# A change to a kernel

A Trainium2 kernel in raw Bass. Each change is traced through the code before it is run; then its result is given, and at the end why.

## The inputs

From the reference program:

~~~python
kernel_name = 'mk_cond_resid_d2_seqx_r4_1a746b'
_drawn_inputs = setup_inputs
def setup_inputs(seed: int=0):
    np.random.seed(seed)
    _w = jnp.asarray
    def _rec_inputs():
        import jax
        import jax.numpy as jnp
        _rk = jax.random.key(seed)
        x = -7.109e-05 + 0.9999 * jax.random.normal(jax.random.fold_in(_rk, 1), (32, 64, 512), jnp.float32)
        _lenS = 64 - jax.random.randint(jax.random.fold_in(_rk, 7), (32,), 0, max(1, 64 // 4) + 1, jnp.int32)
        _lenS2 = 64 - jax.random.randint(jax.random.fold_in(_rk, 8), (32,), 0, max(1, 64 // 4) + 1, jnp.int32)
        itok_B_1_198 = jax.random.randint(jax.random.fold_in(_rk, 11), (32,), 1, 199, jnp.int32)
        itok_B_0_6 = jax.random.randint(jax.random.fold_in(_rk, 12), (32,), 0, 7, jnp.int32)
        return (x, itok_B_1_198, itok_B_0_6)
    x, itok_B_1_198, itok_B_0_6 = _rec_inputs()
    def _L0_cond_setup():
        import jax, jax.numpy as jnp
        import numpy as np
        B, C, T = (128, 64, 512)
        S, D = (200, 64)
        key = jax.random.key(seed)
        k1, k2, k3 = jax.random.split(key, 3)
        x = jax.random.normal(k1, (B, C, T), dtype=jnp.float32)
        conditions = jax.random.randint(k2, (B,), 0, S, dtype=jnp.int64)
        weights = jax.random.normal(k3, (S, C, D), dtype=jnp.float32) / jnp.sqrt(jnp.float32(C))
        return {'x': x, 'conditions': conditions, 'weights': weights}
    _L0_cond_all = _L0_cond_setup()
    _L0_cond_in = {k: v for k, v in _L0_cond_all.items() if k in ('weights',)}
    del _L0_cond_all
    def _L1_cond_setup():
        import jax, jax.numpy as jnp
        import numpy as np
        B, T, D_IN, D_OUT = (16, 512, 512, 512)
        N_ADAPTERS, RANK = (8, 16)
        key = jax.random.key(seed)
        k_x, k_w, k_a, k_b, k_s, k_idx = jax.random.split(key, 6)
        x = jax.random.normal(k_x, (B, T, D_IN), dtype=jnp.float32)
        W = jax.random.normal(k_w, (D_OUT, D_IN), dtype=jnp.float32) * (1.0 / np.sqrt(D_IN))
        A = jax.random.normal(k_a, (N_ADAPTERS, RANK, D_IN), dtype=jnp.float32) * 0.02
        Bm = jax.random.normal(k_b, (N_ADAPTERS, D_OUT, RANK), dtype=jnp.float32) * 0.02
        scalings = jnp.ones((N_ADAPTERS,), dtype=jnp.float32)
        adapter_idx = jax.random.randint(k_idx, (B,), 0, N_ADAPTERS, dtype=jnp.int32)
        return {'x': x, 'W': W, 'A': A, 'Bm': Bm, 'scalings': scalings, 'adapter_idx': adapter_idx}
    _L1_cond_all = _L1_cond_setup()
    _L1_cond_in = {k: v for k, v in _L1_cond_all.items() if k in ('W', 'A', 'Bm', 'scalings')}
    del _L1_cond_all
    return {'x': x, 'itok_B_1_198': itok_B_1_198, 'itok_B_0_6': itok_B_0_6, 'L0_cond_weights': _L0_cond_in['weights'], 'L1_cond_W': _L1_cond_in['W'], 'L1_cond_A': _L1_cond_in['A'], 'L1_cond_Bm': _L1_cond_in['Bm'], 'L1_cond_scalings': _L1_cond_in['scalings']}
def setup_inputs(seed=0):
    import zlib
    import numpy as np
    out = dict(_drawn_inputs(seed))
    spreads = {'L1_cond_scalings': (1.0, 0.2)}
    factors = {}
    for name, (base, spread) in spreads.items():
        noise = np.random.default_rng([zlib.crc32(name.encode()), seed]).standard_normal(out[name].shape)
        drawn = base * np.exp(spread * noise) if base else spread * noise
        out[name] = jnp.asarray(drawn.astype(out[name].dtype))
    for name, factor in factors.items():
        out[name] = (out[name] * factor).astype(out[name].dtype)
    return out
~~~

## The kernel

This version passes the check below.

~~~python
from contextlib import ExitStack
import concourse.bass as bass
from concourse import mybir
def adapted_residual_kernel(nc, xt, heads, w0, head_a, head_b, head_c, head_d, w_late_t, a_t, b_t, out):
    fp32 = mybir.dt.float32
    fp32r = mybir.dt.float32r
    int32 = mybir.dt.int32
    ALU = mybir.AluOpType
    ACT = mybir.ActivationFunctionType
    ds = bass.ds
    EARLY = 3
    P, WIDTH = xt.shape[1:]
    TILES = xt.shape[0] + EARLY
    C = w0.shape[1]
    PER = P // C
    K = WIDTH // P
    ADAPTERS, RANK, OUT = b_t.shape
    AC = PER * RANK
    ROW = AC + OUT + AC
    HALF = (OUT + AC) // 2
    LATE = OUT - HALF
    BANK = 512
    GROUPS = 4
    XBUFS = 3
    BBUFS = 4
    WARM_UP = 8
    READ = 2
    LOW_V, LOW_B, LOW_U = 1, 2, 3
    PLAIN = 2
    AHEAD = 6
    FIRST = (AC, 0)
    A_BANK = (1, 0)
    A_AT = BANK - HALF
    Z_PARTS = (((BANK - HALF, 0, HALF), (0, HALF, OUT - HALF)),
               ((BANK - HALF + AC, 0, HALF - AC), (0, HALF - AC, HALF)))
    BANK_AT = (BANK - HALF, 0)
    HH, HL, LH = 0, 1, 2
    PRODUCTS = [(n, k) for n in (HH, LH, HL) for k in range(K)]
    LOW_X_LAST = [(n, k) for n in (HH, HL, LH) for k in range(K)]
    ROWS = (K - 1, *range(K // 2, K - 1), *range(0, K // 2))
    LOWER, UPPER = (0, K // 2), (K // 2, K)
    HEADS = (head_a, head_b, head_c, head_d)
    HEAD_AT = [sum(h.shape[1] for h in HEADS[:i]) for i in range(len(HEADS) + 1)]
    X_HALF = K // 2 * P
    W_AT = (HEAD_AT[0] + X_HALF, HEAD_AT[2])
    X_AT = ((HEAD_AT[0], HEAD_AT[2] + 2 * HALF), (HEAD_AT[1] + HALF, HEAD_AT[3]),
            (HEAD_AT[3] + X_HALF, HEAD_AT[3] + 2 * X_HALF))
    X1_STEP = X_AT[1][1] - X_AT[1][0]
    PIECES = (((0, HALF), LOWER), ((0, HALF), UPPER), ((HALF, OUT), UPPER), ((HALF, OUT), LOWER))
    DIAGONAL = ((1, 2 * P, HALF), (2, 0, P), (3, P, 2 * P), (1, HALF, 3 * P), (0, 3 * P, 4 * P))
    ADDED = (1, 3, 0, 5)
    BATCHES = ((0, 1), (1, 2)) + tuple((t, t + 2) for t in range(2, TILES, 2))
    BATCH_OF = [next(i for i, (a, b) in enumerate(BATCHES) if a <= t < b) for t in range(TILES)]
    ctx = ExitStack()
    with ctx:
        def sb(name, shape, dt):
            return ctx.enter_context(nc.sbuf_tensor(name, shape, dt))
        def ps(name, shape):
            return ctx.enter_context(nc.psum_tensor(name, shape, fp32))
        def sem(name):
            return ctx.enter_context(nc.semaphore(name))
        index_sb = sb("index_sb", [1, 2 * TILES * PER], int32)
        ident = sb("ident", [P, P], fp32)
        own_rank = sb("own_rank", [P, PER, RANK], fp32)
        group_sb = sb("group_sb", [P, GROUPS], fp32)
        warmed = sb("warmed", [1, 1], fp32)
        head = sb("head", [P, X_AT[1][0] + 2 * X1_STEP], fp32)
        w_late = sb("w_late", [P, K, LATE + AC], fp32)
        moving = sb("moving", [P, 2, K, ROW], fp32r)
        a_scales = sb("a_scales", [P, ADAPTERS * K * RANK + ADAPTERS], fp32)
        a_scaled = sb("a_scaled", [P, ADAPTERS, K * RANK], fp32)
        a_table = sb("a_table", [P, ADAPTERS, 2, K * RANK], fp32r)
        b_raw = sb("b_raw", [P, BBUFS, OUT], fp32)
        b_high = sb("b_high", [P, 2, OUT], fp32r)
        b_stack = sb("b_stack", [P, 2, OUT], fp32r)
        x_raw = sb("x_raw", [P, TILES - EARLY, WIDTH], fp32)
        x_high = sb("x_high", [P, XBUFS, WIDTH], fp32r)
        x_low = sb("x_low", [P, XBUFS, WIDTH], fp32r)
        w0_sb = sb("w0_sb", [P, TILES, P], fp32)
        w0_parts = sb("w0_parts", [P, TILES, 2, P], fp32r)
        low_rank = sb("low_rank", [P, 2, PER, RANK, GROUPS], fp32)
        own_low_rank = sb("own_low_rank", [P, PER, RANK], fp32)
        low_rank_parts = sb("low_rank_parts", [P, 2, PER, RANK, GROUPS], fp32r)
        v_high = sb("v_high", [P, 2, P], fp32r)
        v_rest = sb("v_rest", [P, P], fp32)
        v_stack = sb("v_stack", [P, 2, P], fp32r)
        z_high = sb("z_high", [P, 2, OUT], fp32r)
        z_low = sb("z_low", [P, 2, OUT], fp32r)
        z_plain = sb("z_plain", [P, PLAIN, OUT], fp32)
        out_sb = sb("out_sb", [P, TILES, OUT], fp32)
        z_ps = [ps(f"z_ps{i}", [P, 2, BANK]) for i in range(2)]
        out_ps = [ps(f"out_ps{i}", [P, OUT]) for i in range(2)]
        v_ps = [ps(f"v_ps{i}", [P, BANK]) for i in range(2)]
        index_loaded = sem("index_loaded")
        head_loaded = [sem(f"head_loaded{i}") for i in range(len(HEADS))]
        w_late_loaded = sem("w_late_loaded")
        x_loaded = [head_loaded[3]] + [sem(f"x_loaded{t}") for t in range(EARLY, TILES)]
        a_loaded = sem("a_loaded")
        b_loaded = [sem(f"b_loaded{i}") for i in range(BBUFS)]
        w0_loaded = [sem(f"w0_loaded{i}") for i in range(len(BATCHES))]
        ident_step = sem("ident_step")
        ident_ready = sem("ident_ready")
        own_rank_ready = sem("own_rank_ready")
        w0_preset = sem("w0_preset")
        w_diag = sem("w_diag")
        w_high_ready = sem("w_high_ready")
        w_low_ready = sem("w_low_ready")
        a_scaled_ready = sem("a_scaled_ready")
        a_high_ready = sem("a_high_ready")
        a_ready = sem("a_ready")
        raw_cols_ready = sem("raw_cols_ready")
        a_cols_ready = sem("a_cols_ready")
        b_high_ready = sem("b_high_ready")
        groups_ready = sem("groups_ready")
        b_stack_ready = sem("b_stack_ready")
        x_high_ready = sem("x_high_ready")
        x_low_ready = sem("x_low_ready")
        w0_high_ready = sem("w0_high_ready")
        w0_low_ready = sem("w0_low_ready")
        a_bank_done = sem("a_bank_done")
        w_bank_done = sem("w_bank_done")
        plain_bank_done = [sem(f"plain_bank_done{t}") for t in range(PLAIN)]
        plain_rank_ready = [sem(f"plain_rank_ready{t}") for t in range(PLAIN)]
        low_rank_ready = sem("low_rank_ready")
        rank_high_ready = sem("rank_high_ready")
        rank_parts_ready = sem("rank_parts_ready")
        v_rest_ready = sem("v_rest_ready")
        v_done = sem("v_done")
        v_high_ready = sem("v_high_ready")
        v_ready = sem("v_ready")
        z_plain_ready = [sem(f"z_plain_ready{t}") for t in range(PLAIN)]
        z_high_ready = [sem("z_high_a_ready"), sem("z_high_w_ready")]
        z_low_ready = [sem("z_low_a_ready"), sem("z_low_w_ready")]
        out_done = sem("out_done")
        out_ready = sem("out_ready")
        last_done = sem("last_done")
        last_ready = sem("last_ready")
        stored = sem("stored")
        a_raw = a_scales[:, 0:ADAPTERS * K * RANK].rearrange("p (a n) -> p a n", a=ADAPTERS)
        scale_sb = a_scales[:, ADAPTERS * K * RANK:]
        A_PART, W_PART = 0, 1
        def x_count(t):
            return {2: 1, 1: 2}.get(t, t)
        def x_block(t, k):
            at = X_AT[t][k // (K // 2)] + k % (K // 2) * P
            return head[:, at:at + P]
        def x_of(t):
            if t == 1:
                both = head[:, X_AT[1][0]:X_AT[1][0] + 2 * X1_STEP].rearrange("p (h n) -> p h n", h=2)
                return both[:, :, 0:X_HALF]
            return head[:, X_AT[t][0]:X_AT[t][0] + WIDTH] if t < EARLY else x_raw[:, t - EARLY, :]
        def x_part(parts, t):
            to = parts[:, t % XBUFS, :]
            return to.rearrange("p (h n) -> p h n", h=2) if t == 1 else to
        def w_rows(p):
            (c0, _), (k0, k1) = PIECES[p]
            if c0:
                return w_late[:, k0:k1, 0:LATE]
            return head[:, W_AT[p]:W_AT[p] + 2 * HALF].rearrange("p (k n) -> p k n", k=K // 2)
        def w_block(k, c0, c1):
            if c0 >= HALF:
                return w_late[:, k, c0 - HALF:c1 - HALF]
            at = W_AT[k // (K // 2)] + k % (K // 2) * HALF
            return head[:, at + c0:at + c1]
        block = ctx.enter_context(nc.Block())
        def read_indices(eng, kind, t, count, tiles):
            _, values = nc.values_load_multi_w_load_instructions(
                index_sb[0:1, PER * (TILES * kind + t):PER * (TILES * kind + t + tiles)], engines=(eng.engine,), min_val=0, max_val=count - 1)
            return [values[PER * i:PER * (i + 1)] for i in range(tiles)]
        def side(t):
            return 0 if t < PLAIN else t % 2
        def bank_of(t, part):
            return A_BANK[side(t)] if part == A_PART else 1 - A_BANK[side(t)]
        def z_part(t, part):
            bank = bank_of(t, part)
            at, col, n = Z_PARTS[side(t)][bank]
            return z_ps[t % 2][:, bank, at:at + n], col, n
        @block.sync
        def _(sync):
            def load_x(t):
                sync.dma_start(x_raw[:, t - EARLY, :], xt[t - EARLY]).then_inc(x_loaded[t - 2], 16)
            def load_b(which, t):
                if t >= BBUFS:
                    sync.wait_ge(b_stack_ready, t - BBUFS + 1)
                for s in range(PER):
                    sync.dma_start(b_raw[s * C:(s + 1) * C, t % BBUFS, :],
                                   b_t[ds(which[s], 1), :, :].rearrange("a r (g n) -> (a r) g n", g=1)
                                   .to_broadcast([RANK, GROUPS, OUT]),
                                   ).then_inc(b_loaded[t % BBUFS], 16)
            def store(t):
                sync.wait_ge(out_ready, t + 1)
                sync.dma_start(out[PER * t:PER * (t + 1), :, :].rearrange("s c l -> (s c) l"),
                               out_sb[:, t, :]).then_inc(stored, 16)
            sync.dma_start(index_sb[:], heads.rearrange("(a n) -> a n", a=1)).then_inc(index_loaded, 16)
            sync.dma_start(head[:, HEAD_AT[1]:HEAD_AT[2]], head_b).then_inc(head_loaded[1], 16)
            sync.dma_start(head[:, HEAD_AT[3]:HEAD_AT[4]], head_d).then_inc(head_loaded[3], 16)
            sync.dma_start(w_late[:, :, 0:LATE], w_late_t).then_inc(w_late_loaded, 16)
            sync.wait_ge(index_loaded, 16)
            which = read_indices(sync, 1, 0, ADAPTERS, 2 * READ)
            load_b(which[0], 0)
            load_b(which[1], 1)
            load_x(3)
            load_b(which[2], 2)
            load_x(4)
            load_b(which[3], 3)
            for t in range(4, TILES):
                if t % READ == 0:
                    which = read_indices(sync, 1, t, ADAPTERS, READ)
                if t > 4:
                    load_x(t)
                load_b(which[t % READ], t)
                if t >= AHEAD:
                    store(t - AHEAD)
            for t in range(TILES - AHEAD, TILES - 1):
                store(t)
            last = TILES - 1
            _, col, n = z_part(last, W_PART)
            sync.wait_ge(last_ready, 1)
            sync.dma_start(out[PER * last:, :, col:col + n].rearrange("s c l -> (s c) l"),
                           out_sb[:, last, col:col + n]).then_inc(stored, 16)
        @block.gpsimd
        def _(pool):
            nc.gpsimd.memset(ident[:], 0.0).then_inc(ident_step, 1)
            pool.wait_ge(ident_step, 1)
            nc.gpsimd.affine_select(out=ident[:], in_=ident[:], compare_op=ALU.not_equal, fill=1.0,
                                    base=0, pattern=[[-1, P]], channel_multiplier=1).then_inc(ident_ready, 1)
            def take_a(which, t):
                at = 0 if t % 2 and t > 1 else AC + OUT
                if t == 2:
                    pool.wait_ge(plain_bank_done[1], 1)
                if t >= PLAIN + 2:
                    pool.wait_ge(a_bank_done, t - 1 - PLAIN)
                for s in range(PER):
                    dst = moving[:, :, :, at + s * RANK:at + (s + 1) * RANK].rearrange("p h k r -> p (h k) r")
                    src = a_table[:, ds(which[s], 1), :, :].rearrange("p a h (k r) -> p (a h k) r", k=K)
                    nc.gpsimd.tensor_copy(dst, src.bitcast(fp32)).then_inc(a_cols_ready, 1)
            def add_w0(which, t):
                for s in range(PER):
                    pool.dma_start(w0_sb[s * C:(s + 1) * C, t, s * C:(s + 1) * C],
                                   w0[ds(which[s], 1), :, :].rearrange("a c d -> (a c) d"),
                                   accum_op=ALU.add).then_inc(w0_loaded[BATCH_OF[t]], 16)
            pool.wait_ge(index_loaded, 16)
            rows = read_indices(pool, 0, 0, w0.shape[0], 2 * READ)
            pool.wait_ge(w0_preset, 2)
            add_w0(rows[0], 0)
            add_w0(rows[1], 1)
            which = read_indices(pool, 1, 1, ADAPTERS, READ + 1)
            pool.wait_ge(a_ready, 1)
            take_a(which[0], 1)
            add_w0(rows[2], 2)
            add_w0(rows[3], 3)
            take_a(which[1], 2)
            take_a(which[2], 3)
            for t in range(4, TILES):
                if t % READ == 0:
                    rows = read_indices(pool, 0, t, w0.shape[0], READ)
                    which = read_indices(pool, 1, t, ADAPTERS, READ)
                    add_w0(rows[0], t)
                    if t + 1 < TILES:
                        add_w0(rows[1], t + 1)
                take_a(which[t % READ], t)
        @block.scalar
        def _(act):
            act.dma_start(head[:, HEAD_AT[0]:HEAD_AT[1]], head_a).then_inc(head_loaded[0], 16)
            act.dma_start(head[:, HEAD_AT[2]:HEAD_AT[3]], head_c).then_inc(head_loaded[2], 16)
            act.dma_start(a_scales[:], a_t).then_inc(a_loaded, 16)
            nc.scalar.activation(warmed[:], nc.const_aps.tensor(1.0, [1, 1], fp32), ACT.Copy)
            act.wait_ge(index_loaded, 16)
            first = read_indices(act, 1, 0, ADAPTERS, 1)
            def high_of_w(p):
                (c0, c1), (k0, k1) = PIECES[p]
                if p < 2:
                    act.wait_ge(head_loaded[0], 16)
                    act.wait_ge(head_loaded[p + 1], 16)
                else:
                    act.wait_ge(w_late_loaded, 16)
                if ADDED[p]:
                    act.wait_ge(w_diag, ADDED[p])
                nc.scalar.activation(moving[:, 0, k0:k1, AC + c0:AC + c1], w_rows(p),
                                     ACT.Copy).then_inc(w_high_ready, 1)
            def take_raw_a(t):
                at = LATE
                for s in range(PER):
                    dst = w_late[:, :, at + s * RANK:at + (s + 1) * RANK]
                    src = a_raw[:, ds(first[t][s], 1), :].rearrange("p a (k r) -> p (a k) r", k=K)
                    nc.scalar.activation(dst, src, ACT.Copy,
                                         scale=scale_sb[:, ds(first[t][s], 1)]).then_inc(raw_cols_ready, 1)
            def high_of_z(t, part):
                z, col, n = z_part(t, part)
                if part == A_PART:
                    act.wait_ge(low_rank_ready, t - PLAIN + 1)
                else:
                    act.wait_ge(w_bank_done, t + 1)
                if t >= PLAIN + 2:
                    act.wait_ge(out_done, t - 1)
                nc.scalar.activation(z_high[:, t % 2, col:col + n], z, ACT.Copy).then_inc(z_high_ready[part], 1)
            def take_z(t, part):
                z, col, n = z_part(t, part)
                if part == A_PART:
                    act.wait_ge(plain_rank_ready[t], 1)
                else:
                    act.wait_ge(w_bank_done, t + 1)
                nc.scalar.activation(z_plain[:, t, col:col + n], z, ACT.Copy).then_inc(z_plain_ready[t], 1)
            def high_of_b(t):
                act.wait_ge(b_loaded[t % BBUFS], 16 * PER * (t // BBUFS + 1))
                if t >= 2:
                    act.wait_ge(b_stack_ready, t - 1)
                nc.scalar.activation(b_high[:, t % 2, :], b_raw[:, t % BBUFS, :], ACT.Copy,
                                     scale=group_sb[:, LOW_B:LOW_B + 1]).then_inc(b_high_ready, 1)
            def high_of_x(t):
                if t == 1:
                    act.wait_ge(head_loaded[1], 16)
                    act.wait_ge(head_loaded[3], 16)
                else:
                    act.wait_ge(x_loaded[t - 2], 16)
                if t >= PLAIN + XBUFS:
                    act.wait_ge(w_bank_done, t - XBUFS + 1)
                nc.scalar.activation(x_part(x_high, t), x_of(t), ACT.Copy).then_inc(x_high_ready, 1)
            def high_of_v(t):
                act.wait_ge(v_done, t + 1)
                if t >= 2:
                    act.wait_ge(v_ready, t - 1)
                nc.scalar.activation(v_high[:, t % 2, :], v_ps[t % 2][:, 0:P], ACT.Copy,
                                     scale=group_sb[:, LOW_V:LOW_V + 1]).then_inc(v_high_ready, 1)
            def high_of_w0(i):
                first, end = BATCHES[i]
                act.wait_ge(w0_loaded[i], 16 * PER * (end - first))
                nc.scalar.activation(w0_parts[:, first:end, 0, :], w0_sb[:, first:end, :],
                                     ACT.Copy).then_inc(w0_high_ready, 1)
            def high_of_low_rank(t):
                act.wait_ge(low_rank_ready, t - PLAIN + 1)
                if t >= PLAIN + 2:
                    act.wait_ge(v_done, t - 1)
                each = own_low_rank[:].rearrange("p s (r g) -> p s r g", g=1).to_broadcast([P, PER, RANK, LOW_U])
                nc.scalar.activation(low_rank_parts[:, t % 2, :, :, 0:LOW_U], each, ACT.Copy).then_inc(rank_high_ready, 1)
            def take_out(t):
                act.wait_ge(out_done, t + 1)
                nc.scalar.activation(out_sb[:, t, :], out_ps[t % 2][:], ACT.Copy).then_inc(out_ready, 1)
            high_of_w(0)
            high_of_w(1)
            high_of_x(2)
            take_z(0, W_PART)
            act.wait_ge(a_loaded, 16)
            take_raw_a(0)
            take_z(1, W_PART)
            act.wait_ge(a_scaled_ready, 1)
            nc.scalar.activation(a_table[:, :, 0, :], a_scaled[:], ACT.Copy).then_inc(a_high_ready, 1)
            high_of_w(2)
            high_of_w(3)
            high_of_x(1)
            take_z(0, A_PART)
            high_of_z(2, W_PART)
            high_of_v(0)
            act.wait_ge(groups_ready, 2)
            high_of_b(0)
            high_of_x(3)
            high_of_b(1)
            take_z(1, A_PART)
            high_of_w0(BATCH_OF[2])
            high_of_v(1)
            take_out(0)
            high_of_low_rank(2)
            high_of_z(2, A_PART)
            high_of_x(4)
            high_of_v(2)
            high_of_b(2)
            take_out(1)
            last = TILES - 1
            for t in range(3, last):
                if t > 3:
                    high_of_z(t - 1, W_PART)
                if t + 2 < TILES:
                    high_of_x(t + 2)
                high_of_low_rank(t)
                high_of_z(t, A_PART)
                high_of_b(t)
                high_of_v(t)
                take_out(t - 1)
                if t % 2:
                    high_of_w0(BATCH_OF[t + 1])
            high_of_z(last - 1, W_PART)
            high_of_b(last)
            high_of_low_rank(last)
            high_of_z(last, A_PART)
            high_of_v(last)
            high_of_z(last, W_PART)
            take_out(last - 1)
            _, col, n = z_part(last, A_PART)
            act.wait_ge(out_done, last + 1)
            nc.scalar.activation(out_sb[:, last, col:col + n], out_ps[last % 2][:, 0:n],
                                 ACT.Copy).then_inc(out_ready, 1)
            act.wait_ge(out_ready, TILES)
            act.dma_start(out[PER * last:, :, col:col + n].rearrange("s c l -> (s c) l"),
                          out_sb[:, last, col:col + n]).then_inc(stored, 16)
            act.wait_ge(stored, 16 * (TILES + 1))
        @block.vector
        def _(dve):
            def add_diagonal(i):
                k, c0, c1 = DIAGONAL[i]
                if c0 >= HALF:
                    dve.wait_ge(w_late_loaded, 16)
                else:
                    dve.wait_ge(head_loaded[(0, 1, 2, 2)[k]], 16)
                diag = w_block(k, c0, c1)
                nc.vector.tensor_tensor(out=diag, in0=diag, in1=ident[:, c0 - ROWS[k] * P:c1 - ROWS[k] * P],
                                        op=ALU.add).then_inc(w_diag, 1)
            def low_of_x(t):
                dve.wait_ge(x_high_ready, x_count(t))
                nc.vector.tensor_tensor(out=x_part(x_low, t), in0=x_of(t),
                                        in1=x_part(x_high, t).bitcast(fp32),
                                        op=ALU.subtract).then_inc(x_low_ready, 1)
            def low_of_w(p):
                (c0, c1), (k0, k1) = PIECES[p]
                dve.wait_ge(w_high_ready, p + 1)
                nc.vector.tensor_tensor(out=moving[:, 1, k0:k1, AC + c0:AC + c1], in0=w_rows(p),
                                        in1=moving[:, 0, k0:k1, AC + c0:AC + c1].bitcast(fp32),
                                        op=ALU.subtract).then_inc(w_low_ready, 1)
            def low_of_w0(i):
                first, end = BATCHES[i]
                dve.wait_ge(w0_high_ready, i - BATCH_OF[PLAIN] + 1)
                nc.vector.tensor_tensor(out=w0_parts[:, first:end, 1, :], in0=w0_sb[:, first:end, :],
                                        in1=w0_parts[:, first:end, 0, :].bitcast(fp32),
                                        op=ALU.subtract).then_inc(w0_low_ready, 1)
            def low_of_z(t, part):
                z, col, n = z_part(t, part)
                dve.wait_ge(z_high_ready[part], t - PLAIN + 1)
                if t >= PLAIN + 2:
                    dve.wait_ge(out_done, t - 1)
                nc.vector.tensor_tensor(out=z_low[:, t % 2, col:col + n], in0=z,
                                        in1=z_high[:, t % 2, col:col + n].bitcast(fp32),
                                        op=ALU.subtract).then_inc(z_low_ready[part], 1)
            def low_of_b(t):
                dve.wait_ge(b_high_ready, t + 1)
                if t >= 2:
                    dve.wait_ge(out_done, t - 1)
                nc.vector.tensor_tensor(out=b_stack[:, t % 2, :], in0=b_raw[:, t % BBUFS, :],
                                        in1=b_high[:, t % 2, :].bitcast(fp32),
                                        op=ALU.subtract).then_inc(b_stack_ready, 1)
            def take_low_rank(t):
                if t < PLAIN:
                    dve.wait_ge(plain_bank_done[t], 1)
                else:
                    dve.wait_ge(a_bank_done, t - PLAIN + 1)
                if t >= PLAIN + 1:
                    dve.wait_ge(rank_parts_ready, t - PLAIN)
                u = z_ps[t % 2][:, A_BANK[side(t)], A_AT:A_AT + AC]
                if t < PLAIN:
                    each = u.rearrange("p (s r g) -> p s r g", s=PER, g=1).to_broadcast([P, PER, RANK, LOW_U])
                    own = own_rank[:].rearrange("p s (r g) -> p s r g", g=1).to_broadcast([P, PER, RANK, LOW_U])
                    nc.vector.tensor_tensor(out=low_rank[:, t, :, :, 0:LOW_U], in0=each, in1=own,
                                            op=ALU.mult).then_inc(plain_rank_ready[t], 1)
                else:
                    nc.vector.tensor_tensor(out=own_low_rank[:], in0=u.rearrange("p (s r) -> p s r", s=PER),
                                            in1=own_rank[:], op=ALU.mult).then_inc(low_rank_ready, 1)
            def low_of_low_rank(t):
                dve.wait_ge(rank_high_ready, t - PLAIN + 1)
                nc.vector.tensor_tensor(out=low_rank_parts[:, t % 2, :, :, LOW_U], in0=own_low_rank[:],
                                        in1=low_rank_parts[:, t % 2, :, :, 0].bitcast(fp32),
                                        op=ALU.subtract).then_inc(rank_parts_ready, 1)
            def low_of_v(t):
                dve.wait_ge(v_high_ready, t + 1)
                if t >= 2:
                    dve.wait_ge(out_done, t - 1)
                dst = v_stack[:, t % 2, :] if t < PLAIN else v_rest[:]
                nc.vector.tensor_tensor(out=dst, in0=v_ps[t % 2][:, 0:P], in1=v_high[:, t % 2, :].bitcast(fp32),
                                        op=ALU.subtract).then_inc(v_ready if t < PLAIN else v_rest_ready, 1)
                if t >= PLAIN:
                    dve.wait_ge(v_rest_ready, t - PLAIN + 1)
                    nc.vector.scalar_tensor_tensor(out=v_stack[:, t % 2, :], in0=v_ps[t % 2][:, P:2 * P],
                                                   scalar=group_sb[:, LOW_V:LOW_V + 1], in1=v_rest[:],
                                                   op0=ALU.mult, op1=ALU.add).then_inc(v_ready, 1)
            nc.vector.memset(own_rank[:], 0.0).then_inc(own_rank_ready, 1)
            nc.vector.memset(low_rank[:], 0.0).then_inc(own_rank_ready, 1)
            dve.wait_ge(own_rank_ready, 2)
            for s in range(PER):
                nc.vector.memset(own_rank[s * C:(s + 1) * C, s, :], 1.0).then_inc(own_rank_ready, 1)
            dve.wait_ge(ident_ready, 1)
            for g in (LOW_B, LOW_V):
                rows = ident[:].rearrange("p (a r g) -> p g a r", g=GROUPS, r=RANK)[:, g, :, :]
                nc.vector.tensor_reduce(out=group_sb[:, g:g + 1], in_=rows, axis=mybir.AxisListType.XY,
                                        op=ALU.add).then_inc(groups_ready, 1)
            for first, end in ((0, 2 * READ), (2 * READ, TILES)):
                every = ident[:].rearrange("p (a q) -> p a q", a=1).to_broadcast([P, end - first, P])
                nc.vector.tensor_copy(w0_sb[:, first:end, :], every).then_inc(w0_preset, 1)
            add_diagonal(0)
            add_diagonal(1)
            add_diagonal(2)
            low_of_w(0)
            low_of_w(1)
            low_of_x(2)
            dve.wait_ge(a_loaded, 16)
            every = scale_sb.rearrange("p (a q) -> p a q", q=1).to_broadcast([P, ADAPTERS, K * RANK])
            nc.vector.tensor_tensor(out=a_scaled[:], in0=a_raw, in1=every, op=ALU.mult).then_inc(a_scaled_ready, 1)
            add_diagonal(3)
            add_diagonal(4)
            dve.wait_ge(a_high_ready, 1)
            nc.vector.tensor_tensor(out=a_table[:, :, 1, :], in0=a_scaled[:],
                                    in1=a_table[:, :, 0, :].bitcast(fp32),
                                    op=ALU.subtract).then_inc(a_ready, 1)
            low_of_w(2)
            dve.wait_ge(own_rank_ready, 2 + PER)
            take_low_rank(0)
            low_of_w(3)
            low_of_x(1)
            low_of_v(0)
            low_of_z(2, W_PART)
            low_of_b(0)
            take_low_rank(1)
            low_of_x(3)
            low_of_b(1)
            low_of_v(1)
            low_of_w0(BATCH_OF[2])
            take_low_rank(2)
            low_of_low_rank(2)
            low_of_z(2, A_PART)
            low_of_x(4)
            low_of_v(2)
            low_of_b(2)
            last = TILES - 1
            for t in range(3, last):
                if t > 3:
                    low_of_z(t - 1, W_PART)
                take_low_rank(t)
                low_of_low_rank(t)
                low_of_z(t, A_PART)
                if t + 2 < TILES:
                    low_of_x(t + 2)
                low_of_b(t)
                low_of_v(t)
                if t % 2:
                    low_of_w0(BATCH_OF[t + 1])
            low_of_z(last - 1, W_PART)
            take_low_rank(last)
            low_of_low_rank(last)
            low_of_z(last, A_PART)
            low_of_b(last)
            low_of_v(last)
            low_of_z(last, W_PART)
            _, col, n = z_part(last, W_PART)
            dve.wait_ge(last_done, 1)
            nc.vector.tensor_copy(out_sb[:, last, col:col + n], v_ps[(last + 1) % 2][:, 0:n]).then_inc(last_ready, 1)
        @block.tensor
        def _(pe):
            def z_bank(t, part):
                bank = bank_of(t, part)
                return z_ps[t % 2][:, bank, BANK_AT[bank]:BANK_AT[bank] + HALF]
            def plain_products(t, part, ks):
                for n, k in ks:
                    w = w_late[:, k, :] if part == A_PART else w_block(k, 0, HALF)
                    last = nc.tensor.matmul(z_bank(t, part), x_block(t, k), w, start=(n == 0), stop=(n == K - 1))
                return last
            def products(t, part, which):
                at = FIRST[side(t)] + bank_of(t, part) * HALF
                for n, k in which:
                    x = x_low if n == LH else x_high
                    if t < PLAIN and (n, k) == (HL, 0):
                        pe.wait_ge(w_low_ready, len(PIECES))
                    if (n, k) == (HH, 0):
                        pe.wait_ge(x_high_ready, x_count(t))
                    if (n, k) == (LH, 0):
                        pe.wait_ge(x_low_ready, x_count(t))
                    last = nc.tensor.matmul(z_bank(t, part), x[:, t % XBUFS, k * P:(k + 1) * P],
                                            moving[:, int(n == HL), k, at:at + HALF],
                                            start=((n, k) == which[0] if t < PLAIN else (n, k) == PRODUCTS[0]),
                                            stop=((n, k) == which[-1] if t < PLAIN else (n, k) == PRODUCTS[-1]))
                return last
            def a_bank(t):
                pe.wait_ge(a_cols_ready, PER * t)
                if t - 2 < PLAIN:
                    pe.wait_ge(z_plain_ready[t - 2], 2)
                else:
                    pe.wait_ge(z_low_ready[A_PART], t - 1 - PLAIN)
                products(t, A_PART, PRODUCTS).then_inc(a_bank_done, 1)
            def w_bank(t, first, end):
                if first == 0 and t - 2 >= PLAIN:
                    pe.wait_ge(z_low_ready[W_PART], t - 1 - PLAIN)
                last = products(t, W_PART, PRODUCTS[first:end])
                if end == len(PRODUCTS):
                    last.then_inc(w_bank_done, 1)
            def weigh_low_rank(t):
                if t < PLAIN:
                    pe.wait_ge(plain_rank_ready[t], 1)
                    pe.wait_ge(w0_loaded[BATCH_OF[t]], 16 * PER)
                else:
                    pe.wait_ge(rank_parts_ready, t - PLAIN + 1)
                    pe.wait_ge(w0_low_ready, BATCH_OF[t] - BATCH_OF[PLAIN] + 1)
                if t >= 2:
                    pe.wait_ge(v_ready, t - 1)
                if t < PLAIN:
                    nc.tensor.matmul(v_ps[t][:, 0:P], low_rank[:, t].rearrange("p s r g -> p (s r g)"),
                                     w0_sb[:, t, :], start=True, stop=True).then_inc(v_done, 1)
                else:
                    nc.tensor.matmul(v_ps[t % 2][:, 0:2 * P],
                                     low_rank_parts[:, t % 2].rearrange("p s r g -> p (s r g)"),
                                     w0_parts[:, t].rearrange("p h n -> p (h n)"),
                                     start=True, stop=True).then_inc(v_done, 1)
            def add_low_rank(t, dst, col, n, stop):
                pe.wait_ge(v_ready, t + 1)
                pe.wait_ge(b_stack_ready, t + 1)
                return nc.tensor.matmul(dst, v_stack[:, t % 2, :], b_stack[:, t % 2, col:col + n],
                                        start=False, stop=stop)
            def plain_layer0(t):
                pe.wait_ge(w0_loaded[BATCH_OF[t]], 16 * PER)
                pe.wait_ge(z_plain_ready[t], 2)
                nc.tensor.matmul(out_ps[t % 2][:], w0_sb[:, t, :], z_plain[:, t, :], start=True, stop=False)
                add_low_rank(t, out_ps[t % 2][:], 0, OUT, True).then_inc(out_done, 1)
            def layer0(t, dst, col, n, parts):
                pe.wait_ge(w0_low_ready, BATCH_OF[t] - BATCH_OF[PLAIN] + 1)
                for part in parts:
                    pe.wait_ge(z_high_ready[part], t - PLAIN + 1)
                nc.tensor.matmul(dst, w0_parts[:, t, 0, :], z_high[:, t % 2, col:col + n], start=True, stop=False)
                nc.tensor.matmul(dst, w0_parts[:, t, 1, :], z_high[:, t % 2, col:col + n], start=False, stop=False)
                add_low_rank(t, dst, col, n, False)
                for part in parts:
                    pe.wait_ge(z_low_ready[part], t - PLAIN + 1)
                return nc.tensor.matmul(dst, w0_parts[:, t, 0, :], z_low[:, t % 2, col:col + n], start=False, stop=True)
            def whole_layer0(t):
                pe.wait_ge(out_ready, t - 1)
                layer0(t, out_ps[t % 2][:], 0, OUT, (A_PART, W_PART)).then_inc(out_done, 1)
            ones = nc.const_aps.tensor(1.0, [P, P], fp32)
            for _ in range(WARM_UP):
                nc.tensor.matmul(v_ps[1][:, 0:P], ones, ones, start=True, stop=True)
            in_turn = list(enumerate(range(K)))
            without_diagonal_first = list(enumerate((*range(K // 2, K), *reversed(range(K // 2)))))
            pe.wait_ge(head_loaded[0], 16)
            plain_products(0, W_PART, in_turn[:1])
            pe.wait_ge(head_loaded[1], 16)
            plain_products(1, W_PART, in_turn[:1])
            pe.wait_ge(w_diag, 1)
            plain_products(0, W_PART, in_turn[1:2])
            plain_products(1, W_PART, in_turn[1:2])
            pe.wait_ge(w_diag, 2)
            plain_products(0, W_PART, in_turn[2:3])
            pe.wait_ge(w_diag, 3)
            plain_products(0, W_PART, in_turn[3:]).then_inc(w_bank_done, 1)
            pe.wait_ge(head_loaded[3], 16)
            plain_products(1, W_PART, in_turn[2:]).then_inc(w_bank_done, 1)
            pe.wait_ge(z_plain_ready[0], 1)
            pe.wait_ge(w_high_ready, 2)
            w_bank(2, 0, K)
            pe.wait_ge(raw_cols_ready, PER)
            pe.wait_ge(w_late_loaded, 16)
            plain_products(0, A_PART, without_diagonal_first[:2])
            pe.wait_ge(w_diag, 4)
            plain_products(0, A_PART, without_diagonal_first[2:3])
            pe.wait_ge(w_diag, 5)
            plain_products(0, A_PART, without_diagonal_first[3:]).then_inc(plain_bank_done[0], 1)
            w_bank(2, K, 2 * K)
            pe.wait_ge(w_low_ready, 2)
            w_bank(2, 2 * K, 3 * K)
            weigh_low_rank(0)
            pe.wait_ge(w_high_ready, len(PIECES))
            pe.wait_ge(a_cols_ready, PER)
            products(1, A_PART, LOW_X_LAST).then_inc(plain_bank_done[1], 1)
            plain_layer0(0)
            weigh_low_rank(1)
            a_bank(2)
            plain_layer0(1)
            weigh_low_rank(2)
            last = TILES - 1
            for t in range(3, last):
                a_bank(t)
                w_bank(t, 0, 2 * K)
                whole_layer0(t - 1)
                weigh_low_rank(t)
                w_bank(t, 2 * K, 3 * K)
            a_bank(last)
            w_bank(last, 0, 2 * K)
            weigh_low_rank(last)
            w_bank(last, 2 * K, 3 * K)
            whole_layer0(last - 1)
            pe.wait_ge(out_ready, last - 1)
            _, col, n = z_part(last, A_PART)
            layer0(last, out_ps[last % 2][:, 0:n], col, n, (A_PART,)).then_inc(out_done, 1)
            pe.wait_ge(v_ready, last)
            _, col, n = z_part(last, W_PART)
            layer0(last, v_ps[(last + 1) % 2][:, 0:n], col, n, (W_PART,)).then_inc(last_done, 1)
def kernel(x, itok_B_1_198, itok_B_0_6, L0_cond_weights, L1_cond_W, L1_cond_A, L1_cond_Bm, L1_cond_scalings):
    import numpy as np
    import concourse.bacc as bacc
    from concourse import mybir as mb
    from concourse.bass_utils import run_bass_kernel_spmd
    n_adapters, rank, d_in = L1_cond_A.shape
    samples, c, _ = x.shape
    P = 128
    K = d_in // P
    per = P // c
    rows = [K - 1, *range(K // 2, K - 1), *range(0, K // 2)]
    out_w = np.asarray(L1_cond_W).shape[0]
    half = (out_w + per * rank) // 2
    xs = np.asarray(x).reshape(samples // per, P, K, P).transpose(0, 3, 2, 1)[:, :, rows, :]
    ws = np.asarray(L1_cond_W).T.reshape(K, P, out_w)[rows].transpose(1, 0, 2)
    def side_by_side(*parts):
        return np.concatenate([a.reshape(P, -1) for a in parts], axis=1)
    low, high = slice(0, K // 2), slice(K // 2, K)
    arrays = {
        "xt": xs[3:].reshape(samples // per - 3, P, d_in),
        "heads": np.concatenate([np.asarray(itok_B_1_198), np.asarray(itok_B_0_6)]),
        "w0": np.asarray(L0_cond_weights),
        "head_a": side_by_side(xs[0][:, low], ws[:, 0, :half]),
        "head_b": side_by_side(ws[:, 1, :half], xs[1][:, low]),
        "head_c": side_by_side(ws[:, high, :half], xs[0][:, high]),
        "head_d": side_by_side(xs[1][:, high], xs[2]),
        "w_late_t": ws[:, :, half:],
        "a_t": np.concatenate([
            np.asarray(L1_cond_A).reshape(n_adapters, rank, K, P)[:, :, rows].transpose(3, 0, 2, 1).reshape(
                P, n_adapters * K * rank),
            np.broadcast_to(np.asarray(L1_cond_scalings), (P, n_adapters))], axis=1),
        "b_t": np.asarray(L1_cond_Bm).transpose(0, 2, 1),
    }
    arrays = {name: np.ascontiguousarray(a) for name, a in arrays.items()}
    out_shape = np.asarray(x).shape
    nc = bacc.Bacc("TRN2", target_bir_lowering=False, num_devices=1)
    args = [nc.dram_tensor(name, a.shape, mb.dt.from_np(a.dtype), kind="ExternalInput").ap()
            for name, a in arrays.items()]
    args.append(nc.dram_tensor("out", out_shape, mb.dt.float32, kind="ExternalOutput").ap())
    adapted_residual_kernel(nc, *args)
    result = run_bass_kernel_spmd(nc, [arrays], core_ids=[0])
    return result.results[0]["out"]
~~~

## The check

Each version is built for the chip and then run in the instruction-level simulator with its race detector on. The run must end, and the outputs must be finite and agree with the reference within bounds. A version can fail by a data race, a semaphore race, a deadlock, NaN or inf, wrong values, a read of memory that it has not written, or a refusal by the build. The simulator fills memory that was never written with NaN and refuses most reads of bytes that still belong to an earlier tile.

## Change 1, to the kernel above

~~~diff
--- before.py
+++ after.py
@@ -23,7 +23,7 @@
     GROUPS = 4
     XBUFS = 3
     BBUFS = 4
-    WARM_UP = 8
+    WARM_UP = 7
     READ = 2
     LOW_V, LOW_B, LOW_U = 1, 2, 3
     PLAIN = 2
@@ -34,6 +34,7 @@
     Z_PARTS = (((BANK - HALF, 0, HALF), (0, HALF, OUT - HALF)),
                ((BANK - HALF + AC, 0, HALF - AC), (0, HALF - AC, HALF)))
     BANK_AT = (BANK - HALF, 0)
+    RAW_A = (AC + LATE, AC + LATE)
     HH, HL, LH = 0, 1, 2
     PRODUCTS = [(n, k) for n in (HH, LH, HL) for k in range(K)]
     LOW_X_LAST = [(n, k) for n in (HH, HL, LH) for k in range(K)]
@@ -65,7 +66,7 @@
         group_sb = sb("group_sb", [P, GROUPS], fp32)
         warmed = sb("warmed", [1, 1], fp32)
         head = sb("head", [P, X_AT[1][0] + 2 * X1_STEP], fp32)
-        w_late = sb("w_late", [P, K, LATE + AC], fp32)
+        w_late = sb("w_late", [P, K, AC + LATE + AC], fp32)
         moving = sb("moving", [P, 2, K, ROW], fp32r)
         a_scales = sb("a_scales", [P, ADAPTERS * K * RANK + ADAPTERS], fp32)
         a_scaled = sb("a_scaled", [P, ADAPTERS, K * RANK], fp32)
@@ -155,11 +156,11 @@
         def w_rows(p):
             (c0, _), (k0, k1) = PIECES[p]
             if c0:
-                return w_late[:, k0:k1, 0:LATE]
+                return w_late[:, k0:k1, AC:AC + LATE]
             return head[:, W_AT[p]:W_AT[p] + 2 * HALF].rearrange("p (k n) -> p k n", k=K // 2)
         def w_block(k, c0, c1):
             if c0 >= HALF:
-                return w_late[:, k, c0 - HALF:c1 - HALF]
+                return w_late[:, k, AC + c0 - HALF:AC + c1 - HALF]
             at = W_AT[k // (K // 2)] + k % (K // 2) * HALF
             return head[:, at + c0:at + c1]
         block = ctx.enter_context(nc.Block())
@@ -171,9 +172,14 @@
             return 0 if t < PLAIN else t % 2
         def bank_of(t, part):
             return A_BANK[side(t)] if part == A_PART else 1 - A_BANK[side(t)]
+        BORROWED = (PLAIN, W_PART)
         def z_part(t, part):
+            if (t, part) == BORROWED:
+                return out_ps[1][:, 0:HALF], 0, HALF
             bank = bank_of(t, part)
             at, col, n = Z_PARTS[side(t)][bank]
+            if t < PLAIN and part == A_PART and RAW_A[t] == 0:
+                at += AC
             return z_ps[t % 2][:, bank, at:at + n], col, n
         @block.sync
         def _(sync):
@@ -194,7 +200,8 @@
             sync.dma_start(index_sb[:], heads.rearrange("(a n) -> a n", a=1)).then_inc(index_loaded, 16)
             sync.dma_start(head[:, HEAD_AT[1]:HEAD_AT[2]], head_b).then_inc(head_loaded[1], 16)
             sync.dma_start(head[:, HEAD_AT[3]:HEAD_AT[4]], head_d).then_inc(head_loaded[3], 16)
-            sync.dma_start(w_late[:, :, 0:LATE], w_late_t).then_inc(w_late_loaded, 16)
+            sync.dma_start(a_scales[:], a_t).then_inc(a_loaded, 16)
+            sync.dma_start(w_late[:, :, AC:AC + LATE], w_late_t).then_inc(w_late_loaded, 16)
             sync.wait_ge(index_loaded, 16)
             which = read_indices(sync, 1, 0, ADAPTERS, 2 * READ)
             load_b(which[0], 0)
@@ -263,7 +270,6 @@
         def _(act):
             act.dma_start(head[:, HEAD_AT[0]:HEAD_AT[1]], head_a).then_inc(head_loaded[0], 16)
             act.dma_start(head[:, HEAD_AT[2]:HEAD_AT[3]], head_c).then_inc(head_loaded[2], 16)
-            act.dma_start(a_scales[:], a_t).then_inc(a_loaded, 16)
             nc.scalar.activation(warmed[:], nc.const_aps.tensor(1.0, [1, 1], fp32), ACT.Copy)
             act.wait_ge(index_loaded, 16)
             first = read_indices(act, 1, 0, ADAPTERS, 1)
@@ -279,7 +285,7 @@
                 nc.scalar.activation(moving[:, 0, k0:k1, AC + c0:AC + c1], w_rows(p),
                                      ACT.Copy).then_inc(w_high_ready, 1)
             def take_raw_a(t):
-                at = LATE
+                at = RAW_A[t]
                 for s in range(PER):
                     dst = w_late[:, :, at + s * RANK:at + (s + 1) * RANK]
                     src = a_raw[:, ds(first[t][s], 1), :].rearrange("p a (k r) -> p (a k) r", k=K)
@@ -339,16 +345,16 @@
             high_of_w(0)
             high_of_w(1)
             high_of_x(2)
-            take_z(0, W_PART)
             act.wait_ge(a_loaded, 16)
             take_raw_a(0)
+            take_z(0, W_PART)
             take_z(1, W_PART)
             act.wait_ge(a_scaled_ready, 1)
             nc.scalar.activation(a_table[:, :, 0, :], a_scaled[:], ACT.Copy).then_inc(a_high_ready, 1)
             high_of_w(2)
             high_of_w(3)
+            take_z(0, A_PART)
             high_of_x(1)
-            take_z(0, A_PART)
             high_of_z(2, W_PART)
             high_of_v(0)
             act.wait_ge(groups_ready, 2)
@@ -356,9 +362,9 @@
             high_of_x(3)
             high_of_b(1)
             take_z(1, A_PART)
+            take_out(0)
+            high_of_v(1)
             high_of_w0(BATCH_OF[2])
-            high_of_v(1)
-            take_out(0)
             high_of_low_rank(2)
             high_of_z(2, A_PART)
             high_of_x(4)
@@ -443,7 +449,8 @@
                     dve.wait_ge(a_bank_done, t - PLAIN + 1)
                 if t >= PLAIN + 1:
                     dve.wait_ge(rank_parts_ready, t - PLAIN)
-                u = z_ps[t % 2][:, A_BANK[side(t)], A_AT:A_AT + AC]
+                at = 0 if t < PLAIN and RAW_A[t] == 0 else A_AT
+                u = z_ps[t % 2][:, A_BANK[side(t)], at:at + AC]
                 if t < PLAIN:
                     each = u.rearrange("p (s r g) -> p s r g", s=PER, g=1).to_broadcast([P, PER, RANK, LOW_U])
                     own = own_rank[:].rearrange("p s (r g) -> p s r g", g=1).to_broadcast([P, PER, RANK, LOW_U])
@@ -503,8 +510,8 @@
             low_of_w(3)
             low_of_x(1)
             low_of_v(0)
+            low_of_b(0)
             low_of_z(2, W_PART)
-            low_of_b(0)
             take_low_rank(1)
             low_of_x(3)
             low_of_b(1)
@@ -542,11 +549,14 @@
         @block.tensor
         def _(pe):
             def z_bank(t, part):
+                if (t, part) == BORROWED:
+                    return out_ps[1][:, 0:HALF]
                 bank = bank_of(t, part)
                 return z_ps[t % 2][:, bank, BANK_AT[bank]:BANK_AT[bank] + HALF]
             def plain_products(t, part, ks):
                 for n, k in ks:
-                    w = w_late[:, k, :] if part == A_PART else w_block(k, 0, HALF)
+                    at = min(RAW_A[t], AC)
+                    w = w_late[:, k, at:at + LATE + AC] if part == A_PART else w_block(k, 0, HALF)
                     last = nc.tensor.matmul(z_bank(t, part), x_block(t, k), w, start=(n == 0), stop=(n == K - 1))
                 return last
             def products(t, part, which):
@@ -602,7 +612,10 @@
             def plain_layer0(t):
                 pe.wait_ge(w0_loaded[BATCH_OF[t]], 16 * PER)
                 pe.wait_ge(z_plain_ready[t], 2)
+                if t % 2:
+                    pe.wait_ge(z_low_ready[W_PART], 1)
                 nc.tensor.matmul(out_ps[t % 2][:], w0_sb[:, t, :], z_plain[:, t, :], start=True, stop=False)
+            def plain_low_rank(t):
                 add_low_rank(t, out_ps[t % 2][:], 0, OUT, True).then_inc(out_done, 1)
             def layer0(t, dst, col, n, parts):
                 pe.wait_ge(w0_low_ready, BATCH_OF[t] - BATCH_OF[PLAIN] + 1)
@@ -635,9 +648,8 @@
             plain_products(0, W_PART, in_turn[3:]).then_inc(w_bank_done, 1)
             pe.wait_ge(head_loaded[3], 16)
             plain_products(1, W_PART, in_turn[2:]).then_inc(w_bank_done, 1)
-            pe.wait_ge(z_plain_ready[0], 1)
             pe.wait_ge(w_high_ready, 2)
-            w_bank(2, 0, K)
+            w_bank(2, 0, 2 * K)
             pe.wait_ge(raw_cols_ready, PER)
             pe.wait_ge(w_late_loaded, 16)
             plain_products(0, A_PART, without_diagonal_first[:2])
@@ -645,22 +657,25 @@
             plain_products(0, A_PART, without_diagonal_first[2:3])
             pe.wait_ge(w_diag, 5)
             plain_products(0, A_PART, without_diagonal_first[3:]).then_inc(plain_bank_done[0], 1)
-            w_bank(2, K, 2 * K)
             pe.wait_ge(w_low_ready, 2)
             w_bank(2, 2 * K, 3 * K)
             weigh_low_rank(0)
+            plain_layer0(0)
             pe.wait_ge(w_high_ready, len(PIECES))
             pe.wait_ge(a_cols_ready, PER)
             products(1, A_PART, LOW_X_LAST).then_inc(plain_bank_done[1], 1)
-            plain_layer0(0)
+            plain_low_rank(0)
+            pe.wait_ge(z_plain_ready[1], 1)
+            w_bank(3, 0, K)
             weigh_low_rank(1)
             a_bank(2)
             plain_layer0(1)
+            plain_low_rank(1)
             weigh_low_rank(2)
             last = TILES - 1
             for t in range(3, last):
                 a_bank(t)
-                w_bank(t, 0, 2 * K)
+                w_bank(t, K if t == 3 else 0, 2 * K)
                 whole_layer0(t - 1)
                 weigh_low_rank(t)
                 w_bank(t, 2 * K, 3 * K)
~~~

### Trace

1. The hunks in order. Constants: P=128, C=64, PER=2, K=4, RANK=16, OUT=512, AC=32, HALF=272, LATE=240, TILES=16, PLAIN=2.
 - `WARM_UP` goes from 8 to 7, so one matmul fewer into `v_ps[1]`.
 - `RAW_A = (272, 272)` is new. `w_late` widens from 272 to 304 columns; the weights move to columns 32:272 and raw A goes to 272:304.
 - `BORROWED = (2, W_PART)` moves tile 2's W part from `z_ps[0]` bank 0 to `out_ps[1][:, 0:272]`.
 - The `a_scales` load moves from the ACT queue to the SP queue.
 - ACT order: `take_raw_a(0)` before `take_z(0, W_PART)`, `take_z(0, A_PART)` before `high_of_x(1)`, `take_out(0)` and `high_of_v(1)` before `high_of_w0`.
 - DVE: `low_of_b(0)` moves before `low_of_z(2, W_PART)`; `take_low_rank` gets a conditional offset.
 - PE: `plain_products` takes a sliced operand. `plain_layer0` is split, and odd t also waits on `z_low_ready[W_PART]`. The wait `z_plain_ready[0] >= 1` is removed. `w_bank(2, 0, 2 * K)` becomes one run. `plain_layer0(0)` moves earlier. `w_bank(3, 0, K)` is hoisted behind `z_plain_ready[1] >= 1`, and the loop resumes tile 3 at K.

2. Warm-up: those matmuls write `v_ps[1]` with start and stop set, and nothing reads the results. One fewer changes no data.

3. `w_late` offsets. The DMA writes `w_late[:, :, 32:272]`. `w_rows` reads 32:272, and `w_block` reads `AC + c0 - HALF`, so c0=272 maps to column 32. `take_raw_a(0)` writes 272:304. `plain_products` uses `min(272, 32) = 32` and reads 32:304, which is 240 weights plus 32 raw A columns. Columns 0:32 are never written, and no printed line reads them. Growth is 4*32*4 = 512 bytes per partition.

4. `RAW_A[t] == 0` is false for both tiles, so the added offsets in `z_part` and `take_low_rank` stay inactive: z begins at 0 and the low-rank columns at `A_AT` = 240, as the operand order requires.

5. `a_scales` on SP: `a_loaded` still receives 16 from a single DMA, and both readers, `take_raw_a(0)` on ACT and the scaling on DVE, wait for 16. The load depends on nothing. Closed.

6. The borrowed bank. Does anything else touch `out_ps[1]` while tile 2 is there? The PE run `w_bank(2, ...)` writes columns 0:272, the first matmul with start. `high_of_z(2, W_PART)` waits `w_bank_done >= 3`, which the last of the 12 products raises. `low_of_z(2, W_PART)` waits for that ACT read. The next PE write is `plain_layer0(1)`, which has `pe.wait_ge(z_low_ready[W_PART], 1)`. Both reads are then over. Columns match: `at = 32 + 0*272`, giving weights 0..271, and `z_part` returns col 0, n 272.

7. Removed wait `z_plain_ready[0] >= 1`. It protected `z_ps[0]` bank 0 while `take_z(0, W_PART)` read it. Tile 2 no longer writes there, and the next writer is `w_bank(4, ...)`. Before that, `plain_layer0(0)` waits `z_plain_ready[0] >= 2` on PE. Closed.

8. `w_bank(2, 0, 8)`: HH waits `x_high_ready >= 1`, LH waits `x_low_ready >= 1`, and `w_high_ready >= 2` precedes. DVE reaches `low_of_x(2)` using only ACT, `w_diag` and loads, so no cycle with PE arises.

9. `plain_layer0(0)` moved up needs `z_plain_ready[0] >= 2`. ACT reaches `take_z(0, A_PART)` after `high_of_w(3)`, and DVE's `take_low_rank(0)` needs only `plain_bank_done[0]`, already issued. Its group stays open in `out_ps[0]` across `products(1, A_PART, ...)`, which writes `z_ps[1]` bank 1. The Trainium skill's PSUM page ties a start's bit clearing to its own bank, so the open group survives.

10. Hoisted `w_bank(3, 0, K)`. Which bank does it write? `side(3) = 1`, `A_BANK = (1, 0)`, and `bank_of(3, W_PART) = 1 - A_BANK[1] = 1`. The destination is `z_ps[1][:, 1, 0:272]`. What lived there? For tile 1, `side(1) = 0` and `bank_of(1, A_PART) = A_BANK[0] = 1`. So tile 1's A part occupies `z_ps[1][:, 1, 0:272]`, the very same bytes, written by `products(1, A_PART, LOW_X_LAST)` just before.

11. Who reads tile 1's A part? `take_low_rank(1)` on DVE reads columns 240:272 after `plain_bank_done[1]`. `take_z(1, A_PART)` on ACT reads 0:240 after `plain_rank_ready[1]`, and raises `z_plain_ready[1]` to 2. The hoisted call's guard is `pe.wait_ge(z_plain_ready[1], 1)`. The value 1 comes from `take_z(1, W_PART)`, which reads bank 0. It says nothing about bank 1.

12. Does another wait close it? `w_bank` adds its own wait only when `t - 2 >= PLAIN`; 3-2=1, so none. `products` waits `x_high_ready >= 3`, raised by `high_of_x(3)`, which stands before `take_z(1, A_PART)` on ACT. `plain_low_rank(0)` waits `v_ready >= 1` and `b_stack_ready >= 1`; on DVE `low_of_v(0)` and `low_of_b(0)` stand before `take_low_rank(1)`. No wait reaches either reader. In the earlier code `a_bank(3)` waited `z_plain_ready[1] >= 2` before `w_bank(3, ...)`; now that comes after the write.

13. Consequence: once tile 1's products finish, PE may issue the start matmul of tile 3 into bank 1 while DVE and ACT read it. The PSUM page says a TensorE write against a VectorE or ScalarE read of one bank and quadrant is a collision error. Tile 1's values can also be overwritten before being taken.

14. Remaining reorderings. `take_out(0)` needs `out_done >= 1`, issued by `plain_low_rank(0)` without dependence on ACT's later work. `high_of_v(1)` needs `weigh_low_rank(1)`, which needs `plain_rank_ready[1]` from DVE. `a_bank(2)` needs `a_cols_ready >= 4`, and the pool's `take_a` for tile 2 waits only `plain_bank_done[1]`. These waits form no cycle. Tile 3 resuming at K keeps its accumulation, since only `PRODUCTS[0]` starts.

15. Weighing: the only fault found is the unordered write to `z_ps[1]` bank 1. It is missing from the order on every schedule, so the race detector should meet it before wrong outputs are compared. The forecast is a data race between `w_bank(3, 0, K)` on PE and `take_low_rank(1)` or `take_z(1, A_PART)`.

Verdict before the run: it fails with a data race (chance of passing: 3 in 100).

### Result

The version failed with a data race.

~~~text
PsumBankConflict: PSUM bank conflict (core 0): DVE READ(z_ps1) and the earlier PE WRITE(z_ps1) both use PSUM bank 3, partitions 0-31, and nothing orders them: the earlier instruction is PE instruction #49 and engine DVE is only synchronized with PE instructions through #45.
Prior Instruction I-2345 :  PE Matmult out=[dt.float32@z_ps1_set+512:[[1024, 128], [1, 272]]] in=[dt.float32r@moving_set+1424:[[4608, 128], [1, 272]], dt.float32r@x_high_set+256:[[1536, 128], [1, 128]]] start_tensor_calc=False stop_tensor_calc=False tile_size=(128, 128) tile_position=(0, 0) 
Current Instruction I-1962 : DVE TensorTensor wait:S[plain_bank_done1]>=1 out=[dt.float32@low_rank_set+128:[[256, 128], [4, 32], [1, 3]]] in=[dt.float32@z_ps1_set+752:[[1024, 128], [1, 32], [0, 3]], dt.float32@own_rank_set:[[32, 128], [1, 32], [0, 3]]] op=AluOpType.mult  update:S[plain_rank_ready1]++1
~~~

## Trying a fix

Steps 10 to 12 found it. Write: offset 512, `moving` offset 1424 = 2*576 + 272, tile 3's k = 2 product. Read: `take_low_rank(1)` at 752 = 512 + 240. The guard must count `take_z(1, A_PART)`, so 2; that read already follows DVE's through `plain_rank_ready[1]`.

~~~diff
--- before.py
+++ after.py
@@ -666,5 +666,5 @@
             products(1, A_PART, LOW_X_LAST).then_inc(plain_bank_done[1], 1)
             plain_low_rank(0)
-            pe.wait_ge(z_plain_ready[1], 1)
+            pe.wait_ge(z_plain_ready[1], 2)
             w_bank(3, 0, K)
             weigh_low_rank(1)
~~~

Count 2 orders tile 3's start after both readers of `z_ps[1]` bank 1, and the hoist stays. The new risk is a cycle. DVE needs `plain_bank_done[1]`, already issued; ACT before `take_z(1, A_PART)` needs only earlier PE work, DVE results and loads. `high_of_v(1)`, which needs the later `weigh_low_rank(1)`, stands behind it. The space total is unchanged. A second fault in the other reorderings could have been hidden, but their waits recount cleanly. Chance of passing: 93 in 100.

The patched version passed the check.

The pass bears out the forecast: with count 2 no conflict remained and no cycle formed (not run on a chip). The patch cures the fault. The hoist stays ahead of `weigh_low_rank(1)`. What goes is its overlap with the two reads of tile 1's A part; `weigh_low_rank(1)`, next in PE's queue, now also stands behind ACT's `take_z(1, A_PART)`. The change's other hunks were not tested one by one.

## Why change 1 failed

The rule is the message's bank conflict: a TensorE write and another engine's access to one bank need an order between them. The Trainium skill's PSUM page has the same rule for the chip, per bank and quadrant, where a meeting raises an error and spoils data. Before the change, `plain_layer0(1)` and `a_bank(3)`, which both wait for `z_plain_ready[1]` to reach 2, gave that order by standing ahead of the whole of `w_bank(3, ...)`. A chip would be harmed wherever they overlap, and also where the write came first, since the reads would then take tile 3's sums (not run).

The trace in hindsight. Steps 10 to 12 decided it: the shared bank 1, the guard met by bank 0's reader, and no other wait.

Step 8 is false in "using only ACT, `w_diag` and loads": DVE also passes `dve.wait_ge(ident_ready, 1)`, raised by Pool. Pool waits only on its own `ident_step` before that, so no cycle follows.

Step 9 is false in "needs only `plain_bank_done[0]`": `dve.wait_ge(own_rank_ready, 2 + PER)` stands directly before `take_low_rank(0)`, and `low_of_w(2)` ahead of it waits `w_high_ready >= 3`. Neither depends on the moved `plain_layer0(0)`.

The patched version keeps the borrowed `out_ps[1]` and the removed `z_plain_ready[0]` wait, so under this checker steps 6 and 7 hold. No second fault showed.

To carry over. When an accumulation run is hoisted above another tile's work, compute the PSUM bank it writes for that tile and name every reader of the bank's last contents. Then check that the wait's exact semaphore value can be reached only after all of those reads, directly or through another wait, and not already after the read of a neighbouring bank.
